# A change to a kernel

A Trainium2 kernel in Tile for eight cores. Each change is traced through the code before it is run; then its result is given, and at the end why.

## The inputs

From the reference program:

~~~python
kernel_name = 'mk_macaron_d1_jaxref_r8_bceeae'
_drawn_inputs = setup_float32
def setup_float32(seed: int=0):
    np.random.seed(seed)
    _w = jnp.asarray
    def _L0_attn_setup():
        import jax, jax.numpy as jnp
        import numpy as np
        B, S, E, H = (2, 256, 128, 16)
        D = E // H
        key = jax.random.key(0)
        ks = jax.random.split(key, 5)
        return {'hidden_states': jax.random.normal(ks[0], (B, S, E), dtype=jnp.float32), 'c_attn_w': jax.random.normal(ks[1], (E, 3 * E), dtype=jnp.float32) * 0.02, 'c_attn_b': jax.random.normal(ks[2], (3 * E,), dtype=jnp.float32) * 0.02, 'c_proj_w': jax.random.normal(ks[3], (E, E), dtype=jnp.float32) * 0.02, 'c_proj_b': jax.random.normal(ks[4], (E,), dtype=jnp.float32) * 0.02}
    _L0_attn_in = _L0_attn_setup()
    def _L0_ffn_setup():
        import jax, jax.numpy as jnp
        import numpy as np
        H, I, E_ROUTED, TOP_K = (128, 352, 7, 2)
        B, S = (4, 256)
        def _expert(h, g, u, d):
            return jnp.einsum('...i,hi->...h', jax.nn.silu(h @ g.T) * (h @ u.T), d)
        key = jax.random.key(0)
        ks = jax.random.split(key, 10)
        sc = 0.02
        return {'x': jax.random.normal(ks[0], (B, S, H), dtype=jnp.float32), 'sg': jax.random.normal(ks[1], (I, H), dtype=jnp.float32) * sc, 'su': jax.random.normal(ks[2], (I, H), dtype=jnp.float32) * sc, 'sd': jax.random.normal(ks[3], (H, I), dtype=jnp.float32) * sc, 'rg': jax.random.normal(ks[4], (E_ROUTED, I, H), dtype=jnp.float32) * sc, 'ru': jax.random.normal(ks[5], (E_ROUTED, I, H), dtype=jnp.float32) * sc, 'rd': jax.random.normal(ks[6], (E_ROUTED, H, I), dtype=jnp.float32) * sc, 'wr': jax.random.normal(ks[7], (E_ROUTED, H), dtype=jnp.float32) * sc, 'rb': jnp.zeros((E_ROUTED,), dtype=jnp.float32)}
    _L0_ffn_in = _L0_ffn_setup()
    _d = {'L0_attn_hidden_states': _L0_attn_in['hidden_states'], 'L0_attn_c_attn_w': _L0_attn_in['c_attn_w'], 'L0_attn_c_attn_b': _L0_attn_in['c_attn_b'], 'L0_attn_c_proj_w': _L0_attn_in['c_proj_w'], 'L0_attn_c_proj_b': _L0_attn_in['c_proj_b'], 'L0_ffn_sg': _L0_ffn_in['sg'], 'L0_ffn_su': _L0_ffn_in['su'], 'L0_ffn_sd': _L0_ffn_in['sd'], 'L0_ffn_rg': _L0_ffn_in['rg'], 'L0_ffn_ru': _L0_ffn_in['ru'], 'L0_ffn_rd': _L0_ffn_in['rd'], 'L0_ffn_wr': _L0_ffn_in['wr'], 'L0_ffn_rb': _L0_ffn_in['rb']}
    _x0 = _d['L0_attn_hidden_states']
    _d['L0_attn_hidden_states'] = jax.random.normal(jax.random.fold_in(jax.random.key(0), 1), (2, 1024, 128), dtype=_x0.dtype)
    del _x0
    return _d
def setup_float32(seed=0):
    import zlib
    import numpy as np
    out = dict(_drawn_inputs(seed))
    spreads = {'L0_ffn_rb': (0.0, 0.8)}
    factors = {'L0_attn_c_attn_w': 8.0,
     'L0_attn_c_attn_b': 8.0,
     'L0_attn_c_proj_w': 8.0,
     'L0_attn_c_proj_b': 2.77,
     'L0_ffn_sg': 5.527,
     'L0_ffn_su': 5.253,
     'L0_ffn_sd': 5.278,
     'L0_ffn_rg': 8.0,
     'L0_ffn_ru': 8.0,
     'L0_ffn_rd': 8.0,
     'L0_ffn_wr': 8.0}
    for name, (base, spread) in spreads.items():
        noise = np.random.default_rng([zlib.crc32(name.encode()), seed]).standard_normal(out[name].shape)
        drawn = base * np.exp(spread * noise) if base else spread * noise
        out[name] = jnp.asarray(drawn.astype(out[name].dtype))
    for name, factor in factors.items():
        out[name] = (out[name] * factor).astype(out[name].dtype)
    return out
def setup_inputs():
    return {k: jnp.asarray(v).astype(jnp.bfloat16) for k, v in setup_float32(0).items()}
~~~

## The kernel

This version passes the check below.

~~~python
import ml_dtypes
import numpy as np
import concourse.bass as bass
from concourse import mybir
BF = mybir.dt.bfloat16
F32 = mybir.dt.float32
HF = mybir.dt.float16
AF = mybir.ActivationFunctionType
ALU = mybir.AluOpType
AX = mybir.AxisListType
ET = mybir.EngineType
E = 128
NH = 16
D = 8
I = 352
NC11 = 11
TOK = 256
EPS = 1e-5
SCALE = 1.0 / float(np.sqrt(np.float32(D)))
def input_shard_spec():
    return {"L0_attn_hidden_states": ("core_a", None, None)}
def _consts():
    p = np.arange(128)
    ident = np.eye(128, dtype=np.float32)
    slot = (p // 8) % 4
    headmask = (slot[:, None] == np.arange(4)[None, :]).astype(np.float32)
    ones_m = np.broadcast_to(
        (np.arange(4)[:, None] == slot[None, :]).astype(np.float32)[None], (128, 4, 128)
    ).reshape(128, 512)
    table = np.concatenate([ident, headmask, np.zeros((128, 4), np.float32), ones_m], axis=1)
    r, tk, pk = p // 32, (p // 16) % 2, p % 16
    kpos = 8 * pk + 2 * r + tk
    q = np.arange(32)
    masks = np.stack(
        [(8 * (q % 16) + 2 * c + q // 16)[None, :] >= kpos[:, None] for c in range(4)], axis=0
    ).astype(np.float32)
    return table.astype(ml_dtypes.bfloat16), masks.astype(ml_dtypes.bfloat16)
def kernel(tc, ins, outs):
    nc = tc.nc
    x_in = ins["L0_attn_hidden_states"]
    wqkv, bqkv = ins["L0_attn_c_attn_w"], ins["L0_attn_c_attn_b"]
    wpj, bpj = ins["L0_attn_c_proj_w"], ins["L0_attn_c_proj_b"]
    sg, su, sd = ins["L0_ffn_sg"], ins["L0_ffn_su"], ins["L0_ffn_sd"]
    rg, ru, rd = ins["L0_ffn_rg"], ins["L0_ffn_ru"], ins["L0_ffn_rd"]
    wr, rb = ins["L0_ffn_wr"], ins["L0_ffn_rb"]
    out = outs[0]
    table_np, masks_np = _consts()
    table_d = nc.inline_tensor(table_np, name="const_table")
    masks_d = nc.inline_tensor(masks_np, name="mask_table")
    with (
        tc.sbuf_pool(name="persist", bufs=1) as pp,
        tc.sbuf_pool(name="work", bufs=3) as wk,
        tc.psum_pool(name="psb", bufs=3) as pb,
        tc.psum_pool(name="psa", bufs=2) as pa,
    ):
        pid = nc.sync.partition_id()
        cq = nc.sync.snap(pid % 4)
        x_sb = pp.tile([128, 2, E], BF, name="x_sb")
        nc.sync.dma_start(
            out=x_sb[:],
            in_=x_in[:, :, :].rearrange("o (p c t) e -> p (o c) t e", t=2, p=128, c=4)[:, bass.ds(cq, 1), :, :]
            .rearrange("p o t e -> p (o t) e"),
        )
        table = pp.tile([128, 648], BF, name="table")
        nc.scalar.dma_start(out=table[:], in_=table_d[:, :])
        ident = table[:, 0:128]
        hmask_bf = table[:, 128:132]
        ones_m = table[:, 136:648].rearrange("p (i e) -> p i e", i=4)
        def load_gu(shared, routed, nm, eng):
            t = pp.tile([128, 2, NC11, E], BF, name=nm)
            eng.dma_start(out=t[0:32, 0], in_=shared[:, :].rearrange("(p c) h -> p c h", p=32))
            eng.dma_start(out=t[32:128, 0], in_=routed[0:3].rearrange("e (p c) h -> (e p) c h", p=32))
            eng.dma_start(out=t[:, 1], in_=routed[3:7].rearrange("e (p c) h -> (e p) c h", p=32))
            return t
        wr_sb = pp.tile([8, E], BF, name="wr_sb")
        nc.scalar.dma_start(out=wr_sb[0:7, :], in_=wr[:, :])
        rb_bc = pp.tile([128, 8], BF, name="rb_bc")
        nc.scalar.dma_start(out=rb_bc[:, 1:8], in_=rb[:].unsqueeze(0).broadcast_to([128, 7]))
        g_nat = load_gu(sg, rg, "g_nat", nc.sync)
        u_nat = load_gu(su, ru, "u_nat", nc.scalar)
        d_nat = pp.tile([128, 8, I], BF, name="d_nat")
        nc.sync.dma_start(out=d_nat[:, 0], in_=sd[:, :])
        nc.sync.dma_start(out=d_nat[:, 1:8], in_=rd[:, :, :].rearrange("e h i -> h e i"))
        mask01 = pp.tile([128, 32], BF, name="mask01")
        nc.sync.dma_start(
            out=mask01[:], in_=masks_d[bass.ds(cq, 1), :, :].rearrange("o p j -> (o p) j")
        )
        wqkv_sb = pp.tile([128, 384], BF, name="wqkv_sb")
        nc.scalar.dma_start(out=wqkv_sb[:], in_=wqkv[:, :])
        wp_sb = pp.tile([128, 128], BF, name="wp_sb")
        nc.scalar.dma_start(out=wp_sb[:], in_=wpj[:, :])
        bq_sb = pp.tile([128, 3], BF, name="bq_sb")
        nc.scalar.dma_start(out=bq_sb[:], in_=bqkv[:].rearrange("(s p) -> p s", s=3), allow_slow_non_contiguous=True)
        pbias = pp.tile([128, 128], BF, name="pbias")
        nc.scalar.dma_start(out=pbias[:], in_=bpj[:].unsqueeze(0).broadcast_to([128, 128]))
        mask8 = pp.tile([128, 8, 16], BF, name="mask8")
        for j in range(4):
            nc.gpsimd.tensor_copy(mask8[:, 2 * j : 2 * j + 2, :], mask01[:].rearrange("p (t q) -> p t q", t=2))
        ident_h = pp.tile([128, 128], HF, name="ident_h")
        nc.vector.tensor_copy(ident_h[:], ident)
        ident_f = pp.tile([128, 128], F32, name="ident_f")
        nc.vector.tensor_copy(ident_f[:], ident)
        hmask = pp.tile([128, 4], F32, name="hmask")
        nc.vector.tensor_copy(hmask[:], hmask_bf)
        mhalf = pp.tile([128, 2], F32, name="mhalf")
        nc.gpsimd.memset(mhalf[:], -0.5)
        iota_i = pp.tile([128, 8], mybir.dt.int32, name="iota_i")
        nc.gpsimd.iota(iota_i[:], pattern=[[1, 8]], base=0, channel_multiplier=0)
        iota_f = pp.tile([128, 8], F32, name="iota_f")
        nc.vector.tensor_copy(iota_f[:], iota_i[:])
        vm = pp.tile([128, 8, 4, 128], HF, name="vm")
        nc.gpsimd.memset(vm[:], 0.0)
        gT = pp.tile([128, 22, 128], BF, name="gT")
        uT = pp.tile([128, 22, 128], BF, name="uT")
        dT = pp.tile([128, 22, 128], BF, name="dT")
        evac_n = [0]
        def evac(dst, src):
            evac_n[0] += 1
            if evac_n[0] % 2:
                nc.vector.tensor_copy(dst, src)
            else:
                nc.scalar.copy(dst, src)
        def wtrans(dst, srcf, lo, hi):
            ps = pb.tile([128, 2048], BF, name="ps_w", tag="big")
            for k in range(lo, hi):
                cols = slice((k - lo) * 128, (k - lo + 1) * 128)
                if srcf is None:
                    for e in range(4):
                        src = d_nat[:, 4 * (k // 11) + e, :].rearrange("h (p c) -> h p c", c=11)[:, :, k % 11]
                        nc.tensor.transpose(
                            ps[32 * e : 32 * e + 32, cols], src, ident, tile_position=(0, 32 * e)
                        )
                else:
                    nc.tensor.transpose(ps[:, cols], srcf(k), ident)
            evac(dst[:, lo:hi, :], ps[:, 0 : (hi - lo) * 128].rearrange("p (k e) -> p k e", e=128))
        def gsrc(k):
            return g_nat[:, k // 11, k % 11, :]
        def usrc(k):
            return u_nat[:, k // 11, k % 11, :]
        def layernorm(xt, dt_out, nm):
            st = wk.tile([128, 2, 6], F32, name=nm + "_st", tag="ln_st")
            mv = wk.tile([128, 2, 2], F32, name=nm + "_mv", tag="ln_mv")
            for t in range(2):
                nc.vector.bn_stats(st[:, t, :], xt[:, t, :])
                nc.vector.bn_aggr(mv[:, t, :], st[:, t, :])
            ve = wk.tile([128, 2], F32, name=nm + "_ve", tag="ln_ve")
            nc.vector.tensor_scalar(ve[:], mv[:, :, 1], EPS, None, ALU.add)
            rs = wk.tile([128, 2], F32, name=nm + "_rs", tag="ln_rs")
            nc.gpsimd.tensor_tensor(rs[:], ve[:], mhalf[:], ALU.pow)
            xn = wk.tile([128, 2, E], dt_out, name=nm + "_xn", tag="ln_xn" + str(dt_out))
            for t in range(2):
                nc.vector.tensor_scalar(
                    xn[:, t, :], xt[:, t, :], mv[:, t, 0:1], rs[:, t : t + 1], ALU.subtract, ALU.mult
                )
            return xn
        wrT = pp.tile([128, 8], F32, name="wrT")
        def prep_wr():
            ps = pb.tile([128, 2048], BF, name="ps_wr", tag="big")
            nc.tensor.transpose(ps[:, 0:7], wr_sb[0:7, :], ident[0:7, 0:7])
            nc.vector.tensor_copy(wrT[:, 0:7], ps[:, 0:7])
        def ffn(xres, nm, out_dt):
            xn = layernorm(xres, F32, nm)
            psx = pb.tile([128, 1024], F32, name=nm + "_psx", tag="big")
            for t in range(2):
                nc.tensor.transpose(psx[:, t * 128 : (t + 1) * 128], xn[:, t, :], ident_f[:])
            xnT_b = wk.tile([128, TOK], HF, name=nm + "_xnTb", tag="xnTb")
            xnT_f = wk.tile([128, TOK], F32, name=nm + "_xnTf", tag="xnTf")
            nc.vector.tensor_copy(xnT_b[:], psx[:, 0:TOK])
            nc.scalar.copy(xnT_f[:], psx[:, 0:TOK])
            psr = pb.tile([128, 1024], F32, name=nm + "_psr", tag="big")
            for t in range(2):
                nc.tensor.matmul(
                    psr[:, t * 8 : t * 8 + 7], xnT_f[:, t * 128 : (t + 1) * 128], wrT[:, 0:7], start=True, stop=True
                )
            lg = wk.tile([128, 2, 8], F32, name=nm + "_lg", tag="lg")
            nc.gpsimd.memset(lg[:, :, 0:1], -3.0e38)
            nc.vector.tensor_tensor(
                lg[:, :, 1:8],
                psr[:, 0:16].rearrange("p (t e) -> p t e", t=2)[:, :, 0:7],
                rb_bc[:, 1:8].unsqueeze(1).broadcast_to([128, 2, 7]),
                ALU.add,
            )
            m8 = wk.tile([128, 2, 8], F32, name=nm + "_m8", tag="m8")
            ix = wk.tile([128, 2, 8], mybir.dt.uint32, name=nm + "_ix", tag="ix")
            for t in range(2):
                nc.vector.max(m8[:, t, :], lg[:, t, :])
                nc.vector.max_index(ix[:, t, :], m8[:, t, :], lg[:, t, :])
            ixf = wk.tile([128, 2, 2], F32, name=nm + "_ixf", tag="ixf")
            nc.vector.tensor_copy(ixf[:], ix[:, :, 0:2])
            dlt = wk.tile([128, 2], F32, name=nm + "_dl", tag="dlt")
            nc.vector.tensor_tensor(dlt[:], m8[:, :, 0], m8[:, :, 1], ALU.subtract)
            th = wk.tile([128, 2], F32, name=nm + "_th", tag="th")
            nc.scalar.activation(th[:], dlt[:], AF.Tanh, scale=0.5)
            wh = wk.tile([128, 2, 2], F32, name=nm + "_wh", tag="wh")
            nc.vector.tensor_scalar(wh[:, 0, :], th[:], 0.25, 0.25, ALU.mult, ALU.add)
            nc.vector.tensor_scalar(wh[:, 1, :], th[:], -0.25, 0.25, ALU.mult, ALU.add)
            w1 = wk.tile([128, 2, 8], F32, name=nm + "_w1", tag="w1")
            w2 = wk.tile([128, 2, 8], F32, name=nm + "_w2", tag="w2")
            wt = wk.tile([128, 2, 8, 32], HF, name=nm + "_wt", tag="wt")
            for t in range(2):
                nc.vector.tensor_scalar(
                    w1[:, t, :], iota_f[:], ixf[:, t, 0:1], wh[:, 0, t : t + 1], ALU.is_equal, ALU.mult
                )
                nc.vector.tensor_scalar(
                    w2[:, t, :], iota_f[:], ixf[:, t, 1:2], wh[:, 1, t : t + 1], ALU.is_equal, ALU.mult
                )
            nc.vector.memset(w1[:, :, 0:1], 0.5)
            for t in range(2):
                nc.vector.tensor_tensor(
                    wt[:, t],
                    w1[:, t, :].unsqueeze(2).broadcast_to([128, 8, 32]),
                    w2[:, t, :].unsqueeze(2).broadcast_to([128, 8, 32]),
                    ALU.add,
                )
            psw = pb.tile([128, 1024], F32, name=nm + "_psw", tag="big")
            for ab in range(2):
                for t in range(2):
                    nc.tensor.matmul(
                        psw[:, ab * 256 + t * 128 : ab * 256 + (t + 1) * 128],
                        wt[:, t, 4 * ab : 4 * ab + 4, :].rearrange("p e q -> p (e q)"),
                        ident_h[:],
                        start=True,
                        stop=True,
                    )
            wb = wk.tile([128, 2, TOK], HF, name=nm + "_wb", tag="wb")
            nc.vector.tensor_copy(wb[:], psw[:, 0:512].rearrange("p (a t) -> p a t", a=2))
            y = [pa.tile([128, 512], F32, name=nm + f"_y{t}", tag="acc") for t in range(2)]
            for pr in range(11):
                ks = (2 * pr, 2 * pr + 1)
                ps = pb.tile([128, 1024], F32, name=nm + "_gu", tag="big")
                for n, k in enumerate(ks):
                    nc.tensor.matmul(ps[:, n * 256 : (n + 1) * 256], gT[:, k, :], xnT_b[:], start=True, stop=True)
                for n, k in enumerate(ks):
                    nc.tensor.matmul(
                        ps[:, 512 + n * 256 : 512 + (n + 1) * 256], uT[:, k, :], xnT_b[:], start=True, stop=True
                    )
                s = wk.tile([128, 2, TOK], HF, name=nm + "_s", tag="ffn_s")
                nc.scalar.activation(s[:], ps[:, 0:512].rearrange("p (n t) -> p n t", n=2), AF.Silu)
                if pr == 5:
                    wv = wb[:]
                else:
                    wv = wb[:, ks[0] // 11, :].unsqueeze(1).broadcast_to([128, 2, TOK])
                sw = wk.tile([128, 2, TOK], HF, name=nm + "_sw", tag="ffn_sw")
                (nc.gpsimd if pr % 3 == 1 else nc.vector).tensor_tensor(sw[:], s[:], wv, ALU.mult)
                h = wk.tile([128, 2, TOK], HF, name=nm + "_h", tag="ffn_h")
                nc.vector.tensor_tensor(h[:], sw[:], ps[:, 512:1024].rearrange("p (n t) -> p n t", n=2), ALU.mult)
                for n, k in enumerate(ks):
                    for t in range(2):
                        nc.tensor.matmul(
                            y[t][:, 0:128],
                            h[:, n, t * 128 : (t + 1) * 128],
                            dT[:, k, :],
                            start=(k == 0),
                            stop=(k == 21),
                        )
            xo = wk.tile([128, 2, E], out_dt, name=nm + "_xo", tag="xo" + str(out_dt))
            for t in range(2):
                nc.vector.tensor_tensor(xo[:, t, :], y[t][:, 0:128], xres[:, t, :], ALU.add)
            return xo
        prep_wr()
        for lo, hi in ((0, 11), (11, 22)):
            wtrans(gT, gsrc, lo, hi)
            wtrans(uT, usrc, lo, hi)
            wtrans(dT, None, lo, hi)
        psq = pb.tile([128, 2048], BF, name="psq", tag="big")
        nc.tensor.transpose(psq[:, 0:128], wqkv_sb[:, 0:128], ident)
        nc.tensor.transpose(psq[:, 128:256], wqkv_sb[:, 128:256], ident)
        wqkT = pp.tile([128, 2, 128], BF, name="wqkT")
        nc.vector.tensor_copy(wqkT[:], psq[:, 0:256].rearrange("p (s e) -> p s e", s=2))
        psq2 = pb.tile([128, 1024], F32, name="psq2", tag="big")
        nc.tensor.matmul(psq2[:, 0:128], wqkT[:, 0, :], wqkT[:, 1, :], start=True, stop=True)
        nc.tensor.matmul(psq2[:, 128:129], wqkT[:, 1, :], bq_sb[:, 0:1], start=True, stop=True)
        wqk = pp.tile([128, 2, 128], BF, name="wqk")
        nc.vector.tensor_copy(wqk[:, 0], psq2[:, 0:128])
        nc.vector.tensor_tensor(wqk[:, 1], psq2[:, 0:128], wqk[:, 0], ALU.subtract)
        bqk = pp.tile([128, 1], F32, name="bqk")
        nc.vector.tensor_tensor(bqk[:], psq2[:, 128:129], bq_sb[:, 1:2], ALU.add)
        psv = pb.tile([128, 1024], F32, name="psv", tag="big")
        nc.tensor.matmul(psv[:, 0:128], bq_sb[:, 2:3].broadcast_to([128, 128]), wp_sb[:], start=True, stop=True)
        bias_o = pp.tile([128, 128], F32, name="bias_o")
        nc.vector.tensor_tensor(bias_o[:], psv[:, 0:128], pbias[:], ALU.add)
        x1 = ffn(x_sb, "f1", F32)
        xn2 = layernorm(x1, HF, "ln2")
        psT = pb.tile([128, 2048], HF, name="psT", tag="big")
        for t in range(2):
            nc.tensor.transpose(psT[:, t * 128 : (t + 1) * 128], xn2[:, t, :], ident_h[:])
        mineT = pp.tile([128, TOK], HF, name="mineT")
        nc.vector.tensor_copy(mineT[:], psT[:, 0:TOK])
        every = pp.tile([128, 8, TOK], HF, name="every")
        with tc.collective(replica_groups=[list(range(8))], shared_outs=[every[:]], sems=1) as cc:
            (recv,) = cc.sems
            inc = cc.remote_dma_broadcast_einops(every[:], mineT[:], remote_sem=recv, repeat="R p f -> S p R f")
            cc.wait_inc(recv, inc, acquire=[every[:]])
        x1b = pp.tile([128, 2, E], F32, name="x1b")
        nc.gpsimd.tensor_tensor(x1b[:], x1[:], bias_o[:].unsqueeze(1).broadcast_to([128, 2, E]), ALU.add)
        psQ = pb.tile([128, 1024], F32, name="psQ", tag="big")
        for z in range(2):
            nc.tensor.matmul(psQ[:, 0:TOK], wqk[:, z, :], mineT[:], start=(z == 0), stop=(z == 1))
        qm = pp.tile([128, 4, TOK], HF, name="qm")
        for i in range(4):
            nc.vector.tensor_scalar(qm[:, i, :], psQ[:, 0:TOK], bqk[:], hmask[:, i : i + 1], ALU.add, ALU.mult)
        bsel = nc.vector.snap(nc.vector.partition_id() // 4)
        kT = pp.tile([128, 8, 8, 16], HF, name="kT")
        nc.vector.tensor_copy(
            kT[:].rearrange("p b r j -> p r b j"),
            every[:, bass.ds(bsel * 4, 4), :].rearrange("p r (t b j) -> p (r t) b j", t=2, b=8),
        )
        def kblk(b, rows=slice(0, 128)):
            return kT[rows, b].rearrange("p r j -> p (r j)")
        psV = pb.tile([128, 1024], F32, name="psV", tag="big")
        for b in range(8):
            nc.tensor.matmul(
                psV[:, b * 128 : (b + 1) * 128], kblk(b), wqkv_sb[:, 256:384], start=True, stop=True
            )
        for i in range(4):
            dst = vm[:].rearrange("p b i (g s d) -> p i s b g d", g=4, s=4)[:, i, i]
            src = psV[:].rearrange("p (b g s d) -> p s b g d", b=8, g=4, s=4)[:, i]
            if i % 2:
                nc.scalar.copy(dst, src)
            else:
                nc.vector.tensor_copy(dst, src)
        attn = pa.tile([128, 512], F32, name="attn", tag="acc")
        sums = pa.tile([128, 512], F32, name="sums", tag="acc")
        banks = [
            [(0, 0), (0, 1)],
            [(0, 2), (0, 3)],
            [(1, 0), (1, 1)],
            [(1, 2), (1, 3)],
            [(2, 0), (2, 1)],
            [(2, 2), (2, 3)],
            [(3, 0), (3, 1), (6, 0), (6, 1)],
            [(3, 2), (3, 3), (6, 2), (6, 3)],
            [(4, 0), (4, 1), (4, 2), (4, 3)],
            [(5, 0), (5, 1), (5, 2), (5, 3), (7, 0), (7, 1), (7, 2), (7, 3)],
        ]
        units = [(bk, gp) for bk in banks for gp in ((0, 1), (2, 3))]
        pts = {}
        def qk(u):
            bk, gp = units[u]
            ps = pb.tile([128, 1024], F32, name="ps_s", tag="big")
            off = 0
            for kb, i in bk:
                w = 256 - 32 * kb
                for n, g in enumerate(gp):
                    nc.tensor.matmul(
                        ps[:, n * 512 + off : n * 512 + off + w],
                        kblk(kb, slice(32 * g, 32 * g + 32)),
                        qm[32 * g : 32 * g + 32, i, :].rearrange("p (t q) -> p t q", t=2)[:, :, 16 * kb : 128],
                        start=True,
                        stop=True,
                    )
                off += w
            pt = wk.tile([128, 2, 512], BF, name="pt", tag="pt", bufs=6)
            nc.scalar.activation(
                pt[:, :, 0:off],
                ps[:].rearrange("p (n w) -> p n w", n=2)[:, :, 0:off],
                AF.Exp,
                scale=SCALE,
            )
            off = 0
            for kb in sorted({kb for kb, _ in bk}):
                m = sum(1 for kk, _ in bk if kk == kb)
                w = 128 - 16 * kb
                strip = pt[:, :, off : off + 2 * m * w].rearrange("p n (j q) -> p n j q", j=2 * m)[:, :, :, 0:16]
                nc.vector.tensor_tensor(
                    strip,
                    strip,
                    mask8[:, 0 : 2 * m, :].unsqueeze(1).broadcast_to([128, 2, 2 * m, 16]),
                    ALU.mult,
                )
                off += 2 * m * w
            pts[u] = pt
        seen = set()
        def pv(u):
            bk = units[u][0]
            off = 0
            for j, (kb, i) in enumerate(bk):
                w = 256 - 32 * kb
                first = u == 0 and j == 0
                last = u == len(units) - 2 and j == len(bk) - 1
                for acc, wgt in ((attn, vm[:, kb, i]), (sums, ones_m[:, i])):
                    for g in range(4):
                        rows = slice(32 * g, 32 * g + 32)
                        nc.tensor.matmul(
                            acc[rows, 0:256].rearrange("p (t q) -> p t q", t=2)[:, :, 16 * kb : 128],
                            wgt[:, rows],
                            pts[u + g // 2][:, g % 2, off : off + w],
                            start=first,
                            stop=last,
                            tile_position=(0, 32 * g),
                        )
                off += w
        with tc.manual_schedule(engines={ET.PE}):
            nu = len(units)
            for u in range(3):
                qk(u)
            for u in range(0, nu, 2):
                for v in (u + 3, u + 4):
                    if v < nu:
                        qk(v)
                pv(u)
        rsum = pp.tile([128, TOK], F32, name="rsum")
        nc.vector.reciprocal(rsum[:], sums[:, 0:TOK])
        attnT = pp.tile([128, TOK], HF, name="attnT")
        nc.vector.tensor_tensor(attnT[:], attn[:, 0:TOK], rsum[:], ALU.mult)
        psO = pb.tile([128, 1024], F32, name="psO", tag="big")
        for t in range(2):
            nc.tensor.matmul(
                psO[:, t * 128 : (t + 1) * 128], attnT[:, t * 128 : (t + 1) * 128], wp_sb[:], start=True, stop=True
            )
        x2 = pp.tile([128, 2, E], F32, name="x2")
        nc.vector.tensor_tensor(x2[:], psO[:, 0:TOK].rearrange("p (t e) -> p t e", t=2), x1b[:], ALU.add)
        x3 = ffn(x2, "f2", BF)
        fin = pp.tile([128, 8, 2 * E], BF, name="fin")
        with tc.collective(replica_groups=[list(range(8))], shared_outs=[fin[:]], sems=1) as cc:
            (recv,) = cc.sems
            inc = cc.remote_dma_broadcast_einops(
                fin[:], x3[:].rearrange("p t e -> p (t e)"), remote_sem=recv, repeat="R p f -> S p R f"
            )
            cc.wait_inc(recv, inc, acquire=[fin[:]])
        ov = out[:, :, :].rearrange("b (p c t) e -> p b (c t e)", t=2, p=128, c=4)
        for b, eng in ((0, nc.sync), (1, nc.scalar)):
            eng.dma_start(out=ov[:, b], in_=fin[:, 4 * b : 4 * b + 4, :].rearrange("p r f -> p (r f)"))
~~~

## The check

Each version is built for the chip and then run in the instruction-level simulator with its race detector on. The run must end, and the outputs must be finite and agree with the reference within bounds. A version can fail by a data race, a semaphore race, a deadlock, NaN or inf, wrong values, a read of memory that it has not written, or a refusal by the build. The simulator fills memory that was never written with NaN and refuses most reads of bytes that still belong to an earlier tile. Tile gives a tile its slot at its first write; tiles of one tag take their slots in the order in which the code first writes them, while other ready work may be reordered; a deadlock over slots is found when the kernel is built.

## Change 1, to the kernel above

~~~diff
--- before.py
+++ after.py
@@ -137,16 +137,19 @@
             return g_nat[:, k // 11, k % 11, :]
         def usrc(k):
             return u_nat[:, k // 11, k % 11, :]
-        def layernorm(xt, dt_out, nm):
+        def ln_stats(xt, nm):
             st = wk.tile([128, 2, 6], F32, name=nm + "_st", tag="ln_st")
             mv = wk.tile([128, 2, 2], F32, name=nm + "_mv", tag="ln_mv")
             for t in range(2):
                 nc.vector.bn_stats(st[:, t, :], xt[:, t, :])
                 nc.vector.bn_aggr(mv[:, t, :], st[:, t, :])
+            rs = wk.tile([128, 2], F32, name=nm + "_rs", tag="ln_rs")
             ve = wk.tile([128, 2], F32, name=nm + "_ve", tag="ln_ve")
             nc.vector.tensor_scalar(ve[:], mv[:, :, 1], EPS, None, ALU.add)
-            rs = wk.tile([128, 2], F32, name=nm + "_rs", tag="ln_rs")
             nc.gpsimd.tensor_tensor(rs[:], ve[:], mhalf[:], ALU.pow)
+            return mv, rs
+        def ln_apply(xt, stats, dt_out, nm):
+            mv, rs = stats
             xn = wk.tile([128, 2, E], dt_out, name=nm + "_xn", tag="ln_xn" + str(dt_out))
             for t in range(2):
                 nc.vector.tensor_scalar(
@@ -158,129 +161,189 @@
             ps = pb.tile([128, 2048], BF, name="ps_wr", tag="big")
             nc.tensor.transpose(ps[:, 0:7], wr_sb[0:7, :], ident[0:7, 0:7])
             nc.vector.tensor_copy(wrT[:, 0:7], ps[:, 0:7])
-        def ffn(xres, nm, out_dt):
-            xn = layernorm(xres, F32, nm)
-            psx = pb.tile([128, 1024], F32, name=nm + "_psx", tag="big")
-            for t in range(2):
-                nc.tensor.transpose(psx[:, t * 128 : (t + 1) * 128], xn[:, t, :], ident_f[:])
+        lg = pp.tile([128, 2, 8], F32, name="lg")
+        nc.gpsimd.memset(lg[:, :, 0:1], -3.0e38)
+        w16 = pp.tile([128, 2, 8], HF, name="w16")
+        nc.gpsimd.memset(w16[:, :, 0:1], 0.5)
+        FU = [list(range(0, 4)), list(range(4, 8)), list(range(8, 11)),
+              list(range(11, 15)), list(range(15, 19)), list(range(19, 22))]
+        def ffn(xres, nm, out_dt, hooks):
+            def hook(key):
+                for fn in hooks.get(key, ()):
+                    fn()
+            stats = ln_stats(xres, nm)
+            xn_h = ln_apply(xres, stats, HF, nm + "h")
+            xn_f = ln_apply(xres, stats, F32, nm + "f")
             xnT_b = wk.tile([128, TOK], HF, name=nm + "_xnTb", tag="xnTb")
             xnT_f = wk.tile([128, TOK], F32, name=nm + "_xnTf", tag="xnTf")
-            nc.vector.tensor_copy(xnT_b[:], psx[:, 0:TOK])
-            nc.scalar.copy(xnT_f[:], psx[:, 0:TOK])
-            psr = pb.tile([128, 1024], F32, name=nm + "_psr", tag="big")
-            for t in range(2):
-                nc.tensor.matmul(
-                    psr[:, t * 8 : t * 8 + 7], xnT_f[:, t * 128 : (t + 1) * 128], wrT[:, 0:7], start=True, stop=True
-                )
-            lg = wk.tile([128, 2, 8], F32, name=nm + "_lg", tag="lg")
-            nc.gpsimd.memset(lg[:, :, 0:1], -3.0e38)
-            nc.vector.tensor_tensor(
-                lg[:, :, 1:8],
-                psr[:, 0:16].rearrange("p (t e) -> p t e", t=2)[:, :, 0:7],
-                rb_bc[:, 1:8].unsqueeze(1).broadcast_to([128, 2, 7]),
-                ALU.add,
-            )
-            m8 = wk.tile([128, 2, 8], F32, name=nm + "_m8", tag="m8")
-            ix = wk.tile([128, 2, 8], mybir.dt.uint32, name=nm + "_ix", tag="ix")
-            for t in range(2):
-                nc.vector.max(m8[:, t, :], lg[:, t, :])
-                nc.vector.max_index(ix[:, t, :], m8[:, t, :], lg[:, t, :])
-            ixf = wk.tile([128, 2, 2], F32, name=nm + "_ixf", tag="ixf")
-            nc.vector.tensor_copy(ixf[:], ix[:, :, 0:2])
-            dlt = wk.tile([128, 2], F32, name=nm + "_dl", tag="dlt")
-            nc.vector.tensor_tensor(dlt[:], m8[:, :, 0], m8[:, :, 1], ALU.subtract)
-            th = wk.tile([128, 2], F32, name=nm + "_th", tag="th")
-            nc.scalar.activation(th[:], dlt[:], AF.Tanh, scale=0.5)
-            wh = wk.tile([128, 2, 2], F32, name=nm + "_wh", tag="wh")
-            nc.vector.tensor_scalar(wh[:, 0, :], th[:], 0.25, 0.25, ALU.mult, ALU.add)
-            nc.vector.tensor_scalar(wh[:, 1, :], th[:], -0.25, 0.25, ALU.mult, ALU.add)
-            w1 = wk.tile([128, 2, 8], F32, name=nm + "_w1", tag="w1")
-            w2 = wk.tile([128, 2, 8], F32, name=nm + "_w2", tag="w2")
-            wt = wk.tile([128, 2, 8, 32], HF, name=nm + "_wt", tag="wt")
-            for t in range(2):
-                nc.vector.tensor_scalar(
-                    w1[:, t, :], iota_f[:], ixf[:, t, 0:1], wh[:, 0, t : t + 1], ALU.is_equal, ALU.mult
-                )
-                nc.vector.tensor_scalar(
-                    w2[:, t, :], iota_f[:], ixf[:, t, 1:2], wh[:, 1, t : t + 1], ALU.is_equal, ALU.mult
-                )
-            nc.vector.memset(w1[:, :, 0:1], 0.5)
-            for t in range(2):
+            wb = wk.tile([128, 2, TOK], HF, name=nm + "_wb", tag="wb")
+            S, U, SW, H = {}, {}, {}, {}
+            def trans_h():
+                px = pa.tile([128, 1024], HF, name=nm + "_pxh", tag="acc")
+                for t in range(2):
+                    nc.tensor.transpose(px[:, t * 128 : (t + 1) * 128], xn_h[:, t, :], ident_h[:])
+                nc.vector.tensor_copy(xnT_b[:], px[:, 0:TOK])
+            def trans_f():
+                px = pa.tile([128, 512], F32, name=nm + "_pxf", tag="acc")
+                for t in range(2):
+                    nc.tensor.transpose(px[:, t * 128 : (t + 1) * 128], xn_f[:, t, :], ident_f[:])
+                nc.scalar.copy(xnT_f[:], px[:, 0:TOK])
+            def router():
+                psr = pa.tile([128, 512], F32, name=nm + "_psr", tag="acc")
+                for t in range(2):
+                    nc.tensor.matmul(
+                        psr[:, t * 8 : t * 8 + 7], xnT_f[:, t * 128 : (t + 1) * 128], wrT[:, 0:7],
+                        start=True, stop=True,
+                    )
                 nc.vector.tensor_tensor(
-                    wt[:, t],
-                    w1[:, t, :].unsqueeze(2).broadcast_to([128, 8, 32]),
-                    w2[:, t, :].unsqueeze(2).broadcast_to([128, 8, 32]),
+                    lg[:, :, 1:8],
+                    psr[:, 0:16].rearrange("p (t e) -> p t e", t=2)[:, :, 0:7],
+                    rb_bc[:, 1:8].unsqueeze(1).broadcast_to([128, 2, 7]),
                     ALU.add,
                 )
-            psw = pb.tile([128, 1024], F32, name=nm + "_psw", tag="big")
-            for ab in range(2):
-                for t in range(2):
-                    nc.tensor.matmul(
-                        psw[:, ab * 256 + t * 128 : ab * 256 + (t + 1) * 128],
-                        wt[:, t, 4 * ab : 4 * ab + 4, :].rearrange("p e q -> p (e q)"),
-                        ident_h[:],
-                        start=True,
-                        stop=True,
-                    )
-            wb = wk.tile([128, 2, TOK], HF, name=nm + "_wb", tag="wb")
-            nc.vector.tensor_copy(wb[:], psw[:, 0:512].rearrange("p (a t) -> p a t", a=2))
-            y = [pa.tile([128, 512], F32, name=nm + f"_y{t}", tag="acc") for t in range(2)]
-            for pr in range(11):
-                ks = (2 * pr, 2 * pr + 1)
-                ps = pb.tile([128, 1024], F32, name=nm + "_gu", tag="big")
-                for n, k in enumerate(ks):
-                    nc.tensor.matmul(ps[:, n * 256 : (n + 1) * 256], gT[:, k, :], xnT_b[:], start=True, stop=True)
-                for n, k in enumerate(ks):
-                    nc.tensor.matmul(
-                        ps[:, 512 + n * 256 : 512 + (n + 1) * 256], uT[:, k, :], xnT_b[:], start=True, stop=True
-                    )
-                s = wk.tile([128, 2, TOK], HF, name=nm + "_s", tag="ffn_s")
-                nc.scalar.activation(s[:], ps[:, 0:512].rearrange("p (n t) -> p n t", n=2), AF.Silu)
-                if pr == 5:
-                    wv = wb[:]
-                else:
-                    wv = wb[:, ks[0] // 11, :].unsqueeze(1).broadcast_to([128, 2, TOK])
-                sw = wk.tile([128, 2, TOK], HF, name=nm + "_sw", tag="ffn_sw")
-                (nc.gpsimd if pr % 3 == 1 else nc.vector).tensor_tensor(sw[:], s[:], wv, ALU.mult)
-                h = wk.tile([128, 2, TOK], HF, name=nm + "_h", tag="ffn_h")
-                nc.vector.tensor_tensor(h[:], sw[:], ps[:, 512:1024].rearrange("p (n t) -> p n t", n=2), ALU.mult)
-                for n, k in enumerate(ks):
+                m8 = wk.tile([128, 2, 8], F32, name=nm + "_m8", tag="m8")
+                ix = wk.tile([128, 2, 8], mybir.dt.uint32, name=nm + "_ix", tag="ix")
+                for t in range(2):
+                    nc.vector.max(m8[:, t, :], lg[:, t, :])
+                dlt = wk.tile([128, 2], F32, name=nm + "_dl", tag="dlt")
+                nc.vector.tensor_tensor(dlt[:], m8[:, :, 0], m8[:, :, 1], ALU.subtract)
+                th = wk.tile([128, 2], F32, name=nm + "_th", tag="th")
+                nc.scalar.activation(th[:], dlt[:], AF.Tanh, scale=0.5)
+                for t in range(2):
+                    nc.vector.max_index(ix[:, t, :], m8[:, t, :], lg[:, t, :])
+                ixf = wk.tile([128, 2, 2], F32, name=nm + "_ixf", tag="ixf")
+                nc.vector.tensor_copy(ixf[:], ix[:, :, 0:2])
+                wh = wk.tile([128, 2, 2], F32, name=nm + "_wh", tag="wh")
+                nc.vector.tensor_scalar(wh[:, 0, :], th[:], 0.25, 0.25, ALU.mult, ALU.add)
+                nc.vector.tensor_scalar(wh[:, 1, :], th[:], -0.25, 0.25, ALU.mult, ALU.add)
+                w12 = wk.tile([128, 2, 2, 8], F32, name=nm + "_w12", tag="w12")
+                for t in range(2):
+                    for z in range(2):
+                        nc.vector.tensor_scalar(
+                            w12[:, z, t, :], iota_f[:], ixf[:, t, z : z + 1], wh[:, z, t : t + 1],
+                            ALU.is_equal, ALU.mult,
+                        )
+                nc.vector.tensor_tensor(w16[:, :, 1:8], w12[:, 0, :, 1:8], w12[:, 1, :, 1:8], ALU.add)
+                wt = wk.tile([128, 16, 32], HF, name=nm + "_wt", tag="wt")
+                nc.vector.tensor_copy(
+                    wt[:], w16[:].rearrange("p t e -> p (t e)").unsqueeze(2).broadcast_to([128, 16, 32])
+                )
+                return wt
+            def spread(wt):
+                psw = pa.tile([128, 512], F32, name=nm + "_psw", tag="acc")
+                for ab in range(2):
                     for t in range(2):
                         nc.tensor.matmul(
-                            y[t][:, 0:128],
-                            h[:, n, t * 128 : (t + 1) * 128],
-                            dT[:, k, :],
-                            start=(k == 0),
-                            stop=(k == 21),
+                            psw[:, ab * 256 + t * 128 : ab * 256 + (t + 1) * 128],
+                            wt[:, 8 * t + 4 * ab : 8 * t + 4 * ab + 4, :].rearrange("p e q -> p (e q)"),
+                            ident_h[:], start=True, stop=True,
                         )
+                nc.scalar.copy(wb[:], psw[:, 0:512].rearrange("p (a t) -> p a t", a=2))
+            def v3(t, n):
+                return t[:, 0 : n * TOK].rearrange("p (n t) -> p n t", n=n)
+            def wview(u, n):
+                return wb[:, FU[u][0] // 11, :].unsqueeze(1).broadcast_to([128, n, TOK])
+            def G(u):
+                n = len(FU[u])
+                ps = pb.tile([128, 1024], F32, name=nm + "_g", tag="big")
+                for j, k in enumerate(FU[u]):
+                    nc.tensor.matmul(ps[:, j * TOK : (j + 1) * TOK], gT[:, k, :], xnT_b[:], start=True, stop=True)
+                S[u] = wk.tile([128, 4, TOK], HF, name=nm + "_s", tag="ffn_s")
+                nc.scalar.activation(S[u][:, 0:n], v3(ps, n), AF.Silu)
+            def UP(u):
+                n = len(FU[u])
+                ps = pb.tile([128, 1024], F32, name=nm + "_u", tag="big")
+                for j, k in enumerate(FU[u]):
+                    nc.tensor.matmul(ps[:, j * TOK : (j + 1) * TOK], uT[:, k, :], xnT_b[:], start=True, stop=True)
+                H[u] = wk.tile([128, 4, TOK], HF, name=nm + "_h", tag="ffn_h", bufs=4)
+                T = wk.tile([128, 4, TOK], HF, name=nm + "_hw", tag="ffn_hw", bufs=4)
+                eng = nc.gpsimd if u in (1, 3, 5) else nc.vector
+                if u < 3:
+                    nc.vector.tensor_tensor(T[:, 0:n], S[u][:, 0:n], v3(ps, n), ALU.mult)
+                    eng.tensor_tensor(H[u][:, 0:n], T[:, 0:n], wview(u, n), ALU.mult)
+                else:
+                    eng.tensor_tensor(T[:, 0:n], S[u][:, 0:n], wview(u, n), ALU.mult)
+                    nc.vector.tensor_tensor(H[u][:, 0:n], T[:, 0:n], v3(ps, n), ALU.mult)
+            ybox = []
+            def Y(u):
+                if not ybox:
+                    ybox.append(pa.tile([128, 512], F32, name=nm + "_y", tag="acc"))
+                y = ybox[0]
+                for j, k in enumerate(FU[u]):
+                    for t in range(2):
+                        nc.tensor.matmul(
+                            y[:, t * 128 : (t + 1) * 128], H[u][:, j, t * 128 : (t + 1) * 128], dT[:, k, :],
+                            start=(k == 0), stop=(k == 21),
+                        )
+            with tc.manual_schedule(engines={ET.PE}):
+                hook("start")
+                trans_h()
+                hook("xn")
+                G(0)
+                trans_f()
+                hook("g0")
+                G(1)
+                wt = router()
+                UP(0)
+                hook("u0")
+                G(2)
+                UP(1)
+                spread(wt)
+                hook("u1")
+                G(3)
+                UP(2)
+                Y(0)
+                hook("y0")
+                G(4)
+                UP(3)
+                Y(1)
+                hook("y1")
+                G(5)
+                UP(4)
+                Y(2)
+                UP(5)
+                Y(3)
+                Y(4)
+                Y(5)
             xo = wk.tile([128, 2, E], out_dt, name=nm + "_xo", tag="xo" + str(out_dt))
-            for t in range(2):
-                nc.vector.tensor_tensor(xo[:, t, :], y[t][:, 0:128], xres[:, t, :], ALU.add)
+            nc.vector.tensor_tensor(
+                xo[:], ybox[0][:, 0:256].rearrange("p (t e) -> p t e", t=2), xres[:], ALU.add
+            )
             return xo
-        prep_wr()
-        for lo, hi in ((0, 11), (11, 22)):
-            wtrans(gT, gsrc, lo, hi)
-            wtrans(uT, usrc, lo, hi)
-            wtrans(dT, None, lo, hi)
-        psq = pb.tile([128, 2048], BF, name="psq", tag="big")
-        nc.tensor.transpose(psq[:, 0:128], wqkv_sb[:, 0:128], ident)
-        nc.tensor.transpose(psq[:, 128:256], wqkv_sb[:, 128:256], ident)
-        wqkT = pp.tile([128, 2, 128], BF, name="wqkT")
-        nc.vector.tensor_copy(wqkT[:], psq[:, 0:256].rearrange("p (s e) -> p s e", s=2))
-        psq2 = pb.tile([128, 1024], F32, name="psq2", tag="big")
-        nc.tensor.matmul(psq2[:, 0:128], wqkT[:, 0, :], wqkT[:, 1, :], start=True, stop=True)
-        nc.tensor.matmul(psq2[:, 128:129], wqkT[:, 1, :], bq_sb[:, 0:1], start=True, stop=True)
-        wqk = pp.tile([128, 2, 128], BF, name="wqk")
-        nc.vector.tensor_copy(wqk[:, 0], psq2[:, 0:128])
-        nc.vector.tensor_tensor(wqk[:, 1], psq2[:, 0:128], wqk[:, 0], ALU.subtract)
-        bqk = pp.tile([128, 1], F32, name="bqk")
-        nc.vector.tensor_tensor(bqk[:], psq2[:, 128:129], bq_sb[:, 1:2], ALU.add)
-        psv = pb.tile([128, 1024], F32, name="psv", tag="big")
-        nc.tensor.matmul(psv[:, 0:128], bq_sb[:, 2:3].broadcast_to([128, 128]), wp_sb[:], start=True, stop=True)
-        bias_o = pp.tile([128, 128], F32, name="bias_o")
-        nc.vector.tensor_tensor(bias_o[:], psv[:, 0:128], pbias[:], ALU.add)
-        x1 = ffn(x_sb, "f1", F32)
-        xn2 = layernorm(x1, HF, "ln2")
+        def attn_weights():
+            psq = pb.tile([128, 2048], BF, name="psq", tag="big")
+            nc.tensor.transpose(psq[:, 0:128], wqkv_sb[:, 0:128], ident)
+            nc.tensor.transpose(psq[:, 128:256], wqkv_sb[:, 128:256], ident)
+            wqkT = pp.tile([128, 2, 128], BF, name="wqkT")
+            nc.vector.tensor_copy(wqkT[:], psq[:, 0:256].rearrange("p (s e) -> p s e", s=2))
+            psq2 = pb.tile([128, 1024], F32, name="psq2", tag="big")
+            nc.tensor.matmul(psq2[:, 0:128], wqkT[:, 0, :], wqkT[:, 1, :], start=True, stop=True)
+            nc.tensor.matmul(psq2[:, 128:129], wqkT[:, 1, :], bq_sb[:, 0:1], start=True, stop=True)
+            wqk = pp.tile([128, 2, 128], BF, name="wqk")
+            nc.vector.tensor_copy(wqk[:, 0], psq2[:, 0:128])
+            nc.vector.tensor_tensor(wqk[:, 1], psq2[:, 0:128], wqk[:, 0], ALU.subtract)
+            bqk = pp.tile([128, 1], F32, name="bqk")
+            nc.vector.tensor_tensor(bqk[:], psq2[:, 128:129], bq_sb[:, 1:2], ALU.add)
+            psv = pb.tile([128, 1024], F32, name="psv", tag="big")
+            nc.tensor.matmul(psv[:, 0:128], bq_sb[:, 2:3].broadcast_to([128, 128]), wp_sb[:], start=True, stop=True)
+            bias_o = pp.tile([128, 128], F32, name="bias_o")
+            nc.vector.tensor_tensor(bias_o[:], psv[:, 0:128], pbias[:], ALU.add)
+            return wqk, bqk, bias_o
+        box = []
+        hooks = {
+            "start": [prep_wr, lambda: wtrans(gT, gsrc, 0, 11)],
+            "xn": [lambda: wtrans(uT, usrc, 0, 11)],
+            "g0": [],
+            "u0": [lambda: wtrans(gT, gsrc, 11, 22)],
+            "u1": [lambda: wtrans(dT, None, 0, 11)],
+            "y0": [lambda: wtrans(uT, usrc, 11, 22)],
+            "y1": [lambda: wtrans(dT, None, 11, 22), lambda: box.append(attn_weights())],
+        }
+        x1 = ffn(x_sb, "f1", F32, hooks)
+        wqk, bqk, bias_o = box[0]
+        dummy = pp.tile([128, 2], F32, name="dummy")
+        nc.scalar.activation(dummy[:, 0:1], x1[:, 0, 0:1], AF.Exp, scale=0.0)
+        xn2 = ln_apply(x1, ln_stats(x1, "ln2"), HF, "ln2")
         psT = pb.tile([128, 2048], HF, name="psT", tag="big")
         for t in range(2):
             nc.tensor.transpose(psT[:, t * 128 : (t + 1) * 128], xn2[:, t, :], ident_h[:])
@@ -399,6 +462,7 @@
                     if v < nu:
                         qk(v)
                 pv(u)
+        nc.scalar.activation(dummy[:, 1:2], pts[len(units) - 1][:, 0, 0:1], AF.Silu, scale=0.0)
         rsum = pp.tile([128, TOK], F32, name="rsum")
         nc.vector.reciprocal(rsum[:], sums[:, 0:TOK])
         attnT = pp.tile([128, TOK], HF, name="attnT")
@@ -410,7 +474,7 @@
             )
         x2 = pp.tile([128, 2, E], F32, name="x2")
         nc.vector.tensor_tensor(x2[:], psO[:, 0:TOK].rearrange("p (t e) -> p t e", t=2), x1b[:], ALU.add)
-        x3 = ffn(x2, "f2", BF)
+        x3 = ffn(x2, "f2", BF, {})
         fin = pp.tile([128, 8, 2 * E], BF, name="fin")
         with tc.collective(replica_groups=[list(range(8))], shared_outs=[fin[:]], sems=1) as cc:
             (recv,) = cc.sems
~~~

### Trace

1. Hunks in order.
 - `layernorm` splits into `ln_stats` (tags `ln_st`, `ln_mv`, `ln_rs`, `ln_ve`) and `ln_apply` (tag `ln_xn` + dtype).
 - `lg` and `w16` become single persistent tiles, with element 0 of each row set once by `nc.gpsimd.memset`.
 - `ffn` is rewritten as closures: `trans_h`, `trans_f`, `router`, `spread`, `G`, `UP`, `Y`. Transposes, router, `psw` and `y` use PSUM tag `acc` (2 banks). G and U tiles use `big` (3 slots of 4 KiB). Chunks are grouped in `FU` as 4,4,3,4,4,3.
 - `y` becomes one [128,512] F32 tile in place of two.
 - PE order is fixed by `manual_schedule`. Weight preparation moves into hooks.
 - Two `dummy` activations are added, and the second FFN gets `{}`.

2. `ln_stats`/`ln_apply`. `mv` and `rs` are written before return, and `mhalf` is written earlier. `ve` is written before `rs`; moving the `tile()` call of `rs` changes no first write. `xn_h` and `xn_f` have different tags. All operands of the GpSimd pow are in SBUF. This closes on `return mv, rs`.

3. `lg` and `w16`. Is element 0 ever lost? `router` writes only `lg[:, :, 1:8]` and `w16[:, :, 1:8]`, so −3.0e38 and 0.5 persist through both FFNs. The old `w1[:, :, 0:1]` was 0.5, and `w2` at index 0 is 0 because index 0 never wins the top two. The new sum is equal. Flat index t·8+e goes to `wt[8t+4ab : 8t+4ab+4]`, four experts of 32 columns for one half, which matches the old `wt[:, t, 4ab:4ab+4]`.

4. PSUM shapes. `pxh` is [128,1024] HF, 2 KiB, one bank. `pxf`, `psr`, `psw` and `y` are one bank each. `psb` takes 3·2 banks and `psa` 2, eight in all. A G tile with n=4 uses 1024 fp32, and each matmul writes 256 columns inside one bank (0–255, 256–511, 512–767, 768–1023).

5. Slots of `acc` in the first FFN: pxh slot 0, pxf slot 1, psr slot 0, psw slot 1, y slot 0. Each earlier tile is released by a Vector or Scalar instruction that needs no later PE work. The `lg` add frees psr before `y`. No cycle follows from these slots.

6. Weights against the hooks. G(0) reads `gT` 0–3; "start" writes 0–10. UP(0) reads `uT` 0–3; "xn" wrote 0–10. G(2) reads 8–10. "u0" writes `gT` 11–21, and G(3) reads 11–14 after it. "u1" writes `dT` 0–10 before Y(0). "y0" writes `uT` 11–21 before UP(3), which reads 11–14. "y1" writes `dT` 11–21 before Y(3). `prep_wr` precedes `router`. `wqk, bqk, bias_o = box[0]` follows the "y1" hook. Every weight read has a writer ahead of it.

7. `wb`, the expert weights. Who writes it, and where is the first read? It is created by `wb = wk.tile([128, 2, TOK], HF, ...)`. The only write is in `spread`: `nc.scalar.copy(wb[:], psw...)`. The reads are through `wview`, in `UP`: for u<3, `eng.tensor_tensor(H[u][:, 0:n], T[:, 0:n], wview(u, n), ALU.mult)`. The call order is `G(1)`, `wt = router()`, `UP(0)`, `G(2)`, `UP(1)`, `spread(wt)`.

8. By hand: UP(0) has n=4 and `FU[0][0]//11` = 0. Vector multiplies T by `wb[:, 0, :]` broadcast to [128,4,256]. At that point no instruction has written `wb`. UP(1) on GpSimd (u=1) reads `wb[:, 0, :]` too, still ahead of `spread`. UP(2) and later follow `spread` and are good.

9. Can the scheduler carry the write ahead of those reads? Dependencies come from the access history in traced order. A read traced with no earlier write takes no RAW edge, and the later `nc.scalar.copy` takes a WAR edge behind it. `manual_schedule` names only `ET.PE`, and the reads are on Vector and GpSimd. The helper's split for u<3, delaying the weight multiply until after the PSUM multiply, frees the PSUM slot early but does not defer the instruction past `spread`. No deferred call list exists; the closure runs both multiplies at once. So H[0] and H[1] of `f1` take `wb` before any value exists. Moreover the WAR edge keeps the first write of `wb` behind the read, so the read is of an unwritten tile on every schedule.

10. `y` in one bank. `Y(0)` for j=0, k=0 issues t=0 into columns 0:128 with `start=True`, then t=1 into 128:256 with `start=True`. Per the Trainium skill's PSUM page, a start matmul clears the written bits of the whole 2 KiB bank over the quadrants it writes. M is 128, so all four quadrants are cleared, columns 0:128 included. The k=1, t=0 matmul, without start, then finds clear bits and overwrites, so the k=0 product for the first 128-token half is lost. For t=1 the bits stay set and 22 terms add. In the passing code each t had its own tile. This is a second certain fault: token half t=0 misses chunk 0 of 22, that is 1/11 of the shared expert and of routed experts 0–2, in both FFNs. On the chip it gives finite wrong values with no error.

11. `psr` and `psw` also place several groups in a bank with start set, but each is a single matmul with `stop=True`, so nothing accumulates after a clear.

12. GpSimd operands in UP: u=1 reads T and `wb`; u=3,5 read S and `wb`, all SBUF. The products with `v3(ps, n)` stay on `nc.vector`, each with one PSUM input. Legal.

13. `dummy`: the first activation reads `x1`, the second reads `pts[19][:, 0, 0:1]`, written for unit 19. Tag `pt` gets no later tile, so holding that slot blocks nothing.

14. SBUF growth is a few KiB per partition (`ffn_s` doubled, `ffn_h` and `ffn_hw` at 4·2 KiB each, `ffn_sw` gone). It is small against the space.

15. Weighing: two faults are certain. The read of `wb` in UP(0) comes before any write to it and before any Y matmul. The bank-wide clear in Y(0) would give wrong values later on the chip. A refusal of the read may come while building or running, but its kind is a read of never-written memory. The forecast is failure on `wview(0, 4)` in UP(0).

Verdict before the run: it reads memory that it has not written, or goes out of bounds (chance of passing: 2 in 100).

### Result

The version read memory that it had not written, or went out of bounds.

~~~text
concourse.bass_interp.WorkerFailure: Worker process crashed during simulation: 1 (exit code 1), 2 (exit code 1), 3 (exit code 1), 4 (exit code 1), 5 (exit code 1), 6 (exit code 1), 7 (exit code 1), 8 (exit code 1)
Worker 1 raised RuntimeError: Attempt to read data for sbuf tensor f1_wb_182 (id: 40) accessed memory that's uninitialized
(The other workers' errors are in this exception's `raised`, and on stderr.)
~~~

## Trying a fix

Steps 7 to 9 found it: worker 1's `f1_wb_182` (id: 40) is `wb` of `f1`, read through `wview` in `UP(0)` and `UP(1)` before `spread(wt)`. Those multiplies must be traced after `spread`. Step 10's clear of the shared `y` bank also needs mending.

~~~diff
--- before.py
+++ after.py
@@ -261,17 +261,20 @@
                 if u < 3:
                     nc.vector.tensor_tensor(T[:, 0:n], S[u][:, 0:n], v3(ps, n), ALU.mult)
-                    eng.tensor_tensor(H[u][:, 0:n], T[:, 0:n], wview(u, n), ALU.mult)
+                    SW[u] = T
                 else:
                     eng.tensor_tensor(T[:, 0:n], S[u][:, 0:n], wview(u, n), ALU.mult)
                     nc.vector.tensor_tensor(H[u][:, 0:n], T[:, 0:n], v3(ps, n), ALU.mult)
+            def W(u):
+                n = len(FU[u])
+                eng = nc.gpsimd if u == 1 else nc.vector
+                eng.tensor_tensor(H[u][:, 0:n], SW[u][:, 0:n], wview(u, n), ALU.mult)
             ybox = []
             def Y(u):
                 if not ybox:
-                    ybox.append(pa.tile([128, 512], F32, name=nm + "_y", tag="acc"))
-                y = ybox[0]
+                    ybox.extend([pa.tile([128, 512], F32, name=nm + f"_y{t}", tag="acc") for t in range(2)])
                 for j, k in enumerate(FU[u]):
                     for t in range(2):
                         nc.tensor.matmul(
-                            y[:, t * 128 : (t + 1) * 128], H[u][:, j, t * 128 : (t + 1) * 128], dT[:, k, :],
+                            ybox[t][:, 0:128], H[u][:, j, t * 128 : (t + 1) * 128], dT[:, k, :],
                             start=(k == 0), stop=(k == 21),
                         )
@@ -290,7 +293,10 @@
                 UP(1)
                 spread(wt)
+                W(0)
+                W(1)
                 hook("u1")
                 G(3)
                 UP(2)
+                W(2)
                 Y(0)
                 hook("y0")
@@ -307,7 +313,6 @@
                 Y(5)
             xo = wk.tile([128, 2, E], out_dt, name=nm + "_xo", tag="xo" + str(out_dt))
-            nc.vector.tensor_tensor(
-                xo[:], ybox[0][:, 0:256].rearrange("p (t e) -> p t e", t=2), xres[:], ALU.add
-            )
+            for t in range(2):
+                nc.vector.tensor_tensor(xo[:, t, :], ybox[t][:, 0:128], xres[:, t, :], ALU.add)
             return xo
         def attn_weights():
~~~

`W(0)` and `W(1)` now follow the write of `wb`, and every `H[u]` is written before `Y(u)`. The first multiply still frees the `big` slot early. `ffn_hw` has four slots, enough for T of units 0 to 3. Two `acc` tiles keep each sum in its own bank; the second waits only for the copy out of `psw`. The remaining risk is a hidden fault in the new PE order, which looks small. Chance of passing: 88 in 100.

The patched version passed the check.

The patch cures the fault: `W(0)`, `W(1)` and `W(2)` follow `spread(wt)`, and the two multiplies of `UP` stay apart. The pass, not run on a chip, does not test the `ybox` hunks alone. They give up the change's single `y` tile and single final add. Calling `spread(wt)` before `UP(0)` would also mend the read (not run).

## Why change 1 failed

The check refuses a read such as these Vector and GpSimd multiplies make of memory that the run has not written, and by its own dependencies Tile makes a read wait for a write only if that write comes earlier in the traced order. In the passing kernel `nc.vector.tensor_copy(wb[:], ...)` stood before the loop over `pr`, so every reader followed it.

On hardware nothing would refuse the read: by the code, `H[0]` and `H[1]` would be scaled by whatever bytes lay there (not run).

The trace in hindsight. Steps 7 to 9 decided it. The result settles that the build accepted the early read and the simulator refused it.

Step 14 is false in "SBUF growth is a few KiB per partition": `ffn_s` goes from 3 to 6 KiB, `ffn_h` from 3 to 8, `ffn_hw` adds 8 and `ffn_sw` frees 3, which is 13 KiB.

Step 10's second fault stands on the Trainium skill's PSUM page. The failing run stopped before its output could be compared, and the patched version mends both faults at once, so no run shows its effect alone. The patched version lacks it, since each t has its own tile again.

Step 9's account of dependency edges agrees with both runs, though neither tests it alone.

To carry over. When a pipeline is recut into closures called in a new order, find for each tile made outside them the call that first writes it, and check that no earlier call already reads it. Where two sums that are open at once share a PSUM bank and its quadrants, in disjoint columns, check that no matmul after the first one there carries the start flag.
